# A change to a kernel

A Trainium2 kernel in raw Bass. Each change is traced through the code before it is run; then its result is given, and at the end why.

## The inputs

From the reference program:

~~~python
kernel_name = 'mk_adaln_ffn_d2_seqx_r4_9e93fd'
~~~

The reference program's inputs, by name, type and shape:

~~~text
x: float32 [32, 64, 1024]
cond_128: float32 [32, 128]
fside_S_0: float32 [64]
L0_cond_W0: float32 [128, 128]
L0_cond_b0: float32 [128]
L0_cond_W1: float32 [128, 128]
L0_cond_b1: float32 [128]
L0_cond_W2: float32 [128, 8]
L0_cond_b2: float32 [8]
L0_cond_weight: float32 [8, 64, 64, 1]
L0_cond_bias_k: float32 [8, 64]
L0_ffn_gate: float32 [8, 16]
L0_ffn_kernel: float32 [1024, 1024]
L0_ffn_bias: float32 [1024]
L0_ffn_lora_A: float32 [16, 32, 1024]
L0_ffn_lora_B: float32 [16, 1024, 32]
L0_ffn_lora_A_shared: float32 [32, 1024]
L0_ffn_lora_B_shared: float32 [1024, 32]
L1_cond_weight: float32 [64, 16, 9]
L1_cond_c_weight: float32 [64, 128]
L1_ffn_w12: float32 [2048, 1024]
L1_ffn_b12: float32 [2048]
L1_ffn_w3: float32 [1024, 1024]
L1_ffn_b3: float32 [1024]
~~~

## The kernel

This version passes the check below. Parts that the changes do not touch are left out, as marked.

~~~python
import numpy as np
import concourse.bass as bass
from concourse import mybir
from contextlib import ExitStack
F32 = mybir.dt.float32
F32R = mybir.dt.float32r
ALU = mybir.AluOpType
ACT = mybir.ActivationFunctionType
AX = mybir.AxisListType
P = 128
NB, NC, NL = 32, 64, 1024
ROWS = NB * NC
# ... lines 13 to 16 left out
NG, ROWS_G = 8, ROWS // 8
# ... lines 18 to 22 left out
PH, BLK = 8, NL // 8
# ... lines 24 to 26 left out
NJ = NL // P
def layered_kernel(nc, x, cond, fside, c0_w0, c0_b0, c0_w1, c0_b1, c0_w2, c0_b2, c0_weight, c0_bias_k,
# ... lines 29 to 37 left out
    c_dram = nc.dram_tensor("c_scratch", [2, P, 8, 256], F32).ap()
# ... lines 39 to 42 left out
    with ctx:
        BASE = -(-nc.sbuf_base // 64) * 64
        def at(name, shape, kb, dt=F32):
            return nc.alloc_sbuf_tensor_at(name, shape, dt, offset=BASE + int(kb * 1024))
        def sem(name):
            return ctx.enter_context(nc.semaphore(name))
# ... lines 49 to 76 left out
        raw = [at(f"raw{s}", [P, NL], k) for s, k in enumerate((199.75, 203.75, 90, 140))]
# ... lines 78 to 91 left out
        las_raw = at("las_raw", [RANK, NL], 186.25)
# ... lines 93 to 99 left out
        emb_s, emb_t = tiny("emb_s", [NB, ND]), tiny("emb_t", [ND, NB])
        cw_t, biask_s = tiny("cw_t", [ND, NC]), tiny("biask_s", [P, NC])
        fside_s = tiny("fside_s", [NB, NC])
        yb_c, cb_c = tiny("yb_c", [NB, NC]), tiny("cb_c", [NB, NC])
        h1_s, h2_s = tiny("h1_s", [P, NB]), tiny("h2_s", [P, NB])
        gate_c, warm = tiny("gate_c", [P, NG]), tiny("warm", [P, 1])
        m_r = [tiny(f"m{n}", [P, n]) for n in (64, 32, 16, 8)]
        w2_s, gate_t = tiny("w2_s", [P, NE]), tiny("gate_t", [NLORA, NG])
# ... lines 108 to 115 stand in the diff
        Alo = [at(f"w_a_lo{s}", [P, 2, PH, P], k, F32R) for s, k in enumerate((128, 152.25))]
        Sf = [at(f"w_s_f{s}", [P, 4, 4, P], k) for s, k in enumerate((136, 160.25))]
# ... lines 118 to 124 stand in the diff
        r_t = [at(f"r_t{s}", [P, NL], 199.75 + 4 * s) for s in range(2)]
        b3_s = at("b3_s", [P, NL], 90)
        QH = KT // 2
        UNITS = TILES // 2
        def operand(name, f_kb, hi_kb):
            return (at(f"w3_{name}_f", [P, QH, HALF], f_kb), at(f"w3_{name}_hi", [P, QH, HALF], hi_kb, F32R),
# ... lines 131 to 144 stand in the diff
        h_hi1 = [at(f"h_hi1{s}", [P, QH, P], (186.25, 180.25)[s], F32R) for s in range(2)]
        hs_hi = [at(f"hs_hi{s}", [P, 4, QH, P], (104, 168.25)[s], F32R) for s in range(2)]
        res = [at(f"res{s}", [P, 2, NL], 80 + 8 * s) for s in range(2)]
        ps = ctx.enter_context(nc.psum_tensor("ps", [P, 8 * HALF], F32))
# ... lines 149 to 159 left out
        w_free = sem("w_free")
# ... lines 161 to 190 left out
        la_gathered = sem("la_gathered")
# ... lines 192 to 195 left out
        u_mm = sem("u_mm")
        xb_made = sem("xb_made")
        x1_made = sem("x1_made")
        x1_stored = [sem(f"x1_stored{s}") for s in range(2)]
# ... lines 200 to 206 stand in the diff
        turned = sem("turned")
        a_stored, a_in = sem("a_stored"), sem("a_in")
        ws_made, w_hi_made, w_lo_made = sem("ws_made"), sem("w_hi_made"), sem("w_lo_made")
        g_mm = sem("g_mm")
# ... lines 211 to 219 left out
        h_loaded = [sem(f"h_loaded{s}") for s in range(2)]
# ... lines 221 to 240 left out
                eng.wait_ge(raw_free, n + 1 - len(POOL_WK))
        lb_raw = [at(f"lb_raw{s}", [P, NL], 144.25 + 4 * s) for s in range(2)] + [at(f"lb_raw{s}", [P, NL], 74 + 4 * s) for s in (2, 3)]
        LB_FIRST, LB_NEXT = (256, 96), 48
# ... lines 244 to 250 stand in the diff
        def prep_set(n):
            return 1 - n % 2 if n < HALF_UNITS else n % 2
        def block_of(u):
# ... lines 254 to 257 left out
        def lb_result(n):
            return bank(LB_BANKS[n]).rearrange("p (c q b) -> p c q b", c=2, q=PH)
        def lb_part(hl, n):
            m = LB_ORDER[n]
            return (lb_c[hl][m % 2][:, :].rearrange("p (c b q) -> p c q b", c=4, q=PH)
                    [:, 2 * (m // 2):2 * (m // 2) + 2])
        lb_w = lb_dram[0:NG].rearrange("g h (k o r) n -> h o k g r n", k=2, o=2)
# ... lines 265 to 275 left out
        def _(sp):
            def load_raw(n, src, rows=P):
                if n >= 4:
                    wait_slot(sp, n - 4)
                sp.dma_start(raw[n % 4][0:rows, :], src).then_inc(raw_in[n % 4], 16)
# ... lines 281 to 325 left out
            for hl in range(2):
                sp.dma_start(lb_dram[NG, hl], lbs_c[hl][:, :]).then_inc(lbs_stored, 16)
# ... lines 328 to 385 left out
            with sp.Fori(1, 3) as i:
                rows_of_x1(i)
            w12_v = w12.rearrange("(h m j b) l -> h j b m l", h=2, m=4, j=NJ, b=32)
# ... lines 389 to 408 stand in the diff
                if t >= 6:
                    sp.wait_ge(conv_mm, 2 * (t - 6) + 2)
                for part in range(2):
                    k0 = (part * 4 + PAD) % PH
# ... lines 413 to 418 stand in the diff
                rows = slice(half * ROWS // 2, (half + 1) * ROWS // 2)
                sp.dma_start(c_bias[:, rows], bias_dram[1, rows].partition_broadcast(P)).then_inc(c_bias_loaded[half], 16)
            sp.wait_ge(cb_stored, 16)
            load_c_bias(0)
            sp.wait_ge(y_mm, 2 * TILES)
            sp.wait_ge(xb_made, TILES)
            for s in range(2):
                sp.wait_ge(x1_stored[s], 128 * 2)
            for t in range(4):
# ... lines 428 to 447 stand in the diff
            store_c(0)
            store_c(1)
            load_x8(15)
            for k in range(2, 16):
                store_c(k)
            def load_c(blk, slot):
                sp.dma_start(cf[slot][:, :, :], c_dram[blk]).then_inc(c_back[blk], 16)
            def store_h(u):
                j, c0 = block_of(u), (u // HALF_UNITS) * 2 * HALF
# ... lines 457 to 467 left out
            def store_w3(k):
# ... lines 469 to 472 left out
                for i, op in enumerate((3, 4, 2, 6)):
# ... lines 474 to 477 left out
            def load_h(u, s):
                sp.dma_start(h_f[s][:, :, :, :].rearrange("p j t r -> p j (t r)"),
                             h_dram[:, :, ds(u * 2 * P, 2 * P)].rearrange("j p r -> p j r")).then_inc(h_loaded[s], 16)
            def load_res(u, s):
                for a in range(2):
                    sp.dma_start(res[s][:, a, :], r_dram[ds(u * 2 * P + a * P, P), :]).then_inc(res_loaded[s], 16)
            def gate_unit(u):
                if u + 1 < NJ - 2:
# ... lines 486 to 506 stand in the diff
                    sp.wait_ge(w3_stored, 7 * 16 * 4)
                    load_w3_op(0)
                    load_w3_op(1)
                if u == 14:
# ... lines 511 to 517 stand in the diff
                    load_w3_op(2)
                    load_w3_op(3)
                    for n, done in ((4, 3), (5, 4), (6, 5)):
                        sp.wait_ge(g_mm, 7 * u + done)
                        load_w3_op(n)
                    sp.wait_ge(g_mm, 7 * u + 6)
                    load_res(0, 0)
                    sp.wait_ge(g_mm, 7 * u + 7)
# ... lines 526 to 557 left out
        def _(pool):
# ... lines 559 to 574 left out
            def gather_la(g, s):
                for src, c0 in ((la_hi, 0), (la_lo, RANK)):
                    ins = pool.tensor_copy(la_g[s][:, :, c0:c0 + RANK], src[:, :, ds(g * RANK, RANK)].bitcast(F32))
                ins.then_inc(la_gathered, 1)
            for k in POOL_WK:
                pool.wait_ge(wk_hi_made, k + 1)
                pool.tensor_tensor(wk_lo[:, k, :], raw[k % 4][:, :], wk_hi[:, k, :], ALU.subtract).then_inc(wk_lo_pool, 1)
# ... lines 582 to 593 left out
            def x_plus_bias(slot, s):
                pool.tensor_tensor(blocks(x1_t[s]), x_in[slot][:, :].rearrange("p (b h q) -> p h q b", h=2, q=4), fb_v,
                                   ALU.add).then_inc(xb_made, 1)
# ... lines 597 to 622 left out
        def _(act):
            act.sem_inc(c_taken, 8)
            act.dma_start(w0_s[:, :], c0_w0).then_inc(cond_in, 16)
            with nc.allow_non_contiguous_dma(reason="a few columns of small arrays"):
                act.dma_start(b0_s[:, :], c0_b0.rearrange("(p a) -> p a", a=1)).then_inc(cond_in, 16)
                act.dma_start(b1_s[:, :], c0_b1.rearrange("(p a) -> p a", a=1)).then_inc(mlp_in, 16)
                act.dma_start(b2_s[:, :], c0_b2.partition_broadcast(NB)).then_inc(mlp_in, 16)
# ... lines 630 to 644 left out
            def wk_hi_part(k):
                n = raw_of(k)
                act.wait_ge(raw_in[n % 4], 16 * (n // 4 + 1))
                act.activation(wk_hi[:, k, :], raw[n % 4][:, :], ACT.Copy).then_inc(wk_hi_made, 1)
# ... lines 649 to 679 left out
            with nc.allow_non_contiguous_dma(reason="a few columns of small arrays"):
                act.dma_start(f_bias[:, :], f0_bias.partition_broadcast(P)).then_inc(fbias_in, 16)
                for m in range(4):
                    for h in range(2):
                        act.dma_start(b12_s[32 * m:32 * m + 32, h, :],
                                      b12.rearrange("(h m j b) -> h m b j", h=2, m=4, j=NJ)[h, m]).then_inc(b12_in, 16)
# ... lines 686 to 707 left out
            def a_hi(n, half):
                s = prep_set(n)
                if n < HALF_UNITS:
                    act.wait_ge(turned, 2 * n + half + 1)
                    src = Af[s]
                else:
                    act.wait_ge(a_in, 16 * (n - HALF_UNITS + 1))
                    src = raw2
                src, dst = (src[:, 0], Ahi[s][:, 0:8]) if half == 0 else (src[:, 1, 4:], Ahi[s][:, 8:])
                act.activation(dst, src, ACT.Copy).then_inc(w_hi_made, 1)
            def s_hi(n, part):
                s, two = prep_set(n), slice(2 * part, 2 * part + 2)
                act.wait_ge(ws_made, 4 * n + 3 + part)
                act.activation(Shi[s][:, two], Sf[s][:, two], ACT.Copy).then_inc(w_hi_made, 1)
# ... lines 722 to 725 left out
            act.wait_ge(c_taken, 8 + 8)
# ... lines 727 to 731 left out
            def part_copy(u, n):
                x, y = OUT_BANK["x"] + u % 2, OUT_BANK["y"] + u % 2
                act.wait_ge(g_mm, 7 * u + (1, 3, 4)[n])
                if n < 2 and u >= 2:
                    act.wait_ge((ha_stored, hb_stored)[n][u % 2], 16 * (u // 2))
                if n == 2:
                    act.wait_ge(h_made, 4 + 2 * u - 1)
                    if u == 0:
                        for s in range(4):
                            act.wait_ge(c_stored[s], 16 * 4)
                act.activation((s1[u % 2], s2[u % 2], s3)[n][:, :], bank((x, x, y)[n]), ACT.Copy).then_inc(part_copied, 1)
            def silu(u, n):
                act.wait_ge(part_added, 3 * u + (1, 3)[n])
                dst, j = (s1, s2)[n][u % 2], block_of(u)
                act.activation(dst[:, :], dst[:, :], ACT.Silu, bias=b12_s[:, 0, j:j + 1]).then_inc(silu_made, 1)
            def prep_in(u):
                if u < HALF_UNITS - 1:
                    return u + 1
# ... lines 750 to 764 stand in the diff
            act.wait_ge(c_taken, 8 + NB)
            for u in range(HALF_UNITS - 1):
# ... lines 767 to 779 stand in the diff
            c_hi_part(LO_B["b21"], HI_B["b21"])
            act.wait_ge(c_sum_made, 4 + 3)
            c_hi_part(LO_B["t2"], HI_B["t2"])
            silu(U7, 1)
            c_hi_part(LO_B["t3"], HI_B["t3"])
            act.wait_ge(g_mm, 7 * U7 + 6)
            c_hi_part(LO_B["b22"], HI_B["b22"])
            part_copy(U7 + 1, 0)
            act.wait_ge(c_sum_made, 4 + 4)
            c_hi_part(LO_B["t4"], HI_B["t4"])
            silu(U7 + 1, 0)
            part_copy(U7 + 1, 1)
            part_copy(U7 + 1, 2)
            silu(U7 + 1, 1)
            for u in range(HALF_UNITS + 1, GATE_UNITS - 1):
                gate_unit(u)
            def w3_hi_part(n, done):
                act.wait_ge(w3_in[n], 16)
                act.wait_ge(g_mm, 7 * (GATE_UNITS - 1) + done)
                act.activation(W3_OPS[n][1][:, :, :], W3_OPS[n][0][:, :, :], ACT.Copy).then_inc(w3_hi_made, 1)
            def h_hi_part(u, s, loaded):
                act.wait_ge(h_loaded[s], loaded)
                act.activation(h_hi0[s][:, :, :], h_f[s][:, :, 0, :], ACT.Copy).then_inc(h_hi_made, 1)
                act.activation(h_hi1[s][:, :, :], h_f[s][:, QH:, 1, :], ACT.Copy).then_inc(h_hi_made, 1)
# ... lines 804 to 808 left out
            act.wait_ge(g_mm, 7 * U15)
# ... lines 810 to 823 left out
            act.wait_ge(g_mm, 7 * GATE_UNITS)
# ... lines 825 to 831 left out
        def _(dve):
# ... lines 833 to 837 left out
            dve.sem_inc(x1_made, 2)
            dve.sem_inc(h_made, 4)
# ... lines 840 to 844 left out
            dve.tensor_copy(emb_t[:, :], bank(0)[:, 0:NB]).then_inc(emb_taken, 1)
            dve.wait_ge(gate_mm, 1)
            dve.tensor_copy(gate_c[:, :], bank(1)[:, 0:NG]).then_inc(gate_taken, 1)
            dve.wait_ge(gate_taken, 1)
            dve.tensor_tensor(gate_e[:, :, :], gate_c[:, :].unsqueeze(2).to_broadcast([P, NG, R8]),
                              m_r[-1][:, :].unsqueeze(1).to_broadcast([P, NG, R8]), ALU.mult).then_inc(gate_made, 1)
            def la_lo_part(n):
                dve.wait_ge(la_hi_made, n + 1)
                dve.tensor_tensor(la_lo[:, 2 * n:2 * n + 2, 0:NG * RANK], bank(LA_BANKS[n]).rearrange("p (a c) -> p a c", a=2),
                                  la_hi[:, 2 * n:2 * n + 2, 0:NG * RANK], ALU.subtract).then_inc(lora_taken, 1)
            def wk_lo_part(k):
                dve.wait_ge(wk_hi_made, k + 1)
                dve.tensor_tensor(wk_lo[:, k, :], raw[raw_of(k) % 4][:, :], wk_hi[:, k, :], ALU.subtract).then_inc(wk_lo_made, 1)
                dve.wait_ge(wk_lo_made, k + 1 - len(POOL_WK))
                dve.sem_inc(raw_free, 1)
# ... lines 860 to 885 left out
            dve.tensor_copy(yb_c[:, :], bank(0)[0:NB, 256:256 + NC]).then_inc(bias_made, 1)
            def add_bias(t, first=False):
                for h in range(2):
# ... lines 889 to 891 left out
                    dve.tensor_tensor(y_f[h][:, :].rearrange("p (k r) -> p k r", r=P),
                                      bank(h).rearrange("p (k r) -> p k r", r=P),
                                      y_bias[:, ds(t * P, P)].unsqueeze(1).to_broadcast([P, 4, P]), ALU.add).then_inc(y_taken, 1)
# ... lines 895 to 915 left out
            def take_x1(t, s):
                dve.wait_ge(u_mm, t + 5)
                dve.wait_ge(xb_made, t + 1)
                dve.tensor_tensor(blocks(x1_t[s]), bank(2 + 2 * s, 2).rearrange("p (b h q) -> p h q b", h=2, q=4),
                                  blocks(x1_t[s]), ALU.add).then_inc(x1_made, 1)
# ... lines 921 to 938 left out
            dve.tensor_tensor(la_lo[:, :, NG * RANK:], bank(3)[:, 0:KT * RANK].rearrange("p (k r) -> p k r", r=RANK),
                              la_hi[:, :, NG * RANK:], ALU.subtract).then_inc(las_lo_made, 1)
            la_lo_part(0)
            dve.wait_ge(bias_mm, 2)
            dve.tensor_tensor(cb_c[:, :], bank(2)[0:NB, NC:2 * NC], fside_s[:, :], ALU.add).then_inc(bias_made, 1)
# ... lines 944 to 947 left out
            dve.transpose(lbs_t[:, :].rearrange("p (b o q) -> p o q b", b=32, q=PH),
                          raw[RAW_LBS % 4][0:32, :].rearrange("p (o q r) -> p o q r", r=RANK, q=PH)).then_inc(lbs_turned, 1)
            dve.wait_ge(lbs_turned, 1)
            dve.sem_inc(raw_free, 1)
# ... lines 952 to 971 left out
            def residual(t, s, free):
# ... lines 973 to 975 left out
                dve.tensor_tensor(r_t[s][:, :].rearrange("p (b h q) -> p h q b", h=2, q=4), blocks(x1_t[s]),
                                  b3_s[:, :].rearrange("p (b h q) -> p h q b", h=2, q=4), ALU.add).then_inc(r_made, 1)
# ... lines 978 to 1005 left out
            take_x1(15, 1)
            residual(15, 1, 112)
            def turn_w12(n, half):
# ... lines 1009 to 1015 stand in the diff
                a, s = (Af[prep_set(n)] if n < HALF_UNITS else raw2), Sf[prep_set(n)]
                if n >= HALF_UNITS:
                    dve.wait_ge(a_in, 16 * (n - HALF_UNITS + 1))
                a11, a12, a21, a22 = a[:, 0, 0:4], a[:, 0, 4:], a[:, 1, 0:4], a[:, 1, 4:]
                dve.tensor_tensor(s[:, 0], a21, a22, ALU.add).then_inc(ws_made, 1)
                dve.tensor_tensor(s[:, 2], a11, a21, ALU.subtract).then_inc(ws_made, 1)
                dve.wait_ge(ws_made, 4 * n + 1)
                dve.tensor_tensor(s[:, 1], s[:, 0], a11, ALU.subtract).then_inc(ws_made, 1)
                dve.wait_ge(ws_made, 4 * n + 3)
                dve.tensor_tensor(s[:, 3], a12, s[:, 1], ALU.subtract).then_inc(ws_made, 1)
            def s_lo(n, part):
                s, two = prep_set(n), slice(2 * part, 2 * part + 2)
                dve.wait_ge(ws_made, 4 * n + 4)
                dve.wait_ge(w_hi_made, 4 * n + 3 + part)
                dve.tensor_tensor(Slo[s][:, two], Sf[s][:, two], Shi[s][:, two], ALU.subtract).then_inc(w_lo_made, 1)
            def a_lo(n, half):
                s = prep_set(n)
                dve.wait_ge(w_hi_made, 4 * n + 1 + half)
                if n < NJ - 2:
                    dve.wait_ge(a_stored, 16 * (n + 1))
                src = Af[s] if n < HALF_UNITS else raw2
                if half == 0:
                    ins = dve.tensor_tensor(Alo[s][:, 0], src[:, 0], Ahi[s][:, 0:8], ALU.subtract)
                else:
                    ins = dve.tensor_tensor(Alo[s][:, 1, 4:], src[:, 1, 4:], Ahi[s][:, 8:], ALU.subtract)
                ins.then_inc(w_lo_made, 1)
            sums = [0]
            def c_sum(dst, a, b):
                dve.tensor_tensor(cf[dst][:, :, :].rearrange("p b e -> p (b e)"), cf[a][:, :, :].rearrange("p b e -> p (b e)"),
                                  cf[b][:, :, :].rearrange("p b e -> p (b e)"), ALU.subtract).then_inc(c_sum_made, 1)
                sums[0] += 1
                dve.wait_ge(c_sum_made, sums[0])
            def c_lo_part(f, hi, lo, his):
                dve.wait_ge(c_hi_made, his)
                dve.tensor_tensor(cr[lo][:, :, :].rearrange("p b e -> p (b e)"), cf[f][:, :, :].rearrange("p b e -> p (b e)"),
                                  cr[hi][:, :, :].rearrange("p b e -> p (b e)"), ALU.subtract).then_inc(c_lo_made, 1)
            def take_half(b, half, dst):
                src = bank(b % 8).rearrange("p (g q o) -> p q g o", g=GRP, q=PH)[:, 4 * half:4 * half + 4]
                return dve.tensor_tensor(dst.rearrange("p (q g o) -> p q g o", q=4, g=GRP), src,
                                         c_bias[:, b * NC:(b + 1) * NC].rearrange("p (g o) -> p g o", g=GRP)
                                         .unsqueeze(1).to_broadcast([P, 4, GRP, CG]), ALU.add)
            def take_c(b):
                dve.wait_ge(conv_mm, b + 1)
                blk, r = b // 8, b % 8
                take_half(b, 0, cf[(0, 9, 14, 15)[blk]][:, r, :])
                if blk < 2:
                    take_half(b, 1, cf[(2, 10)[blk]][:, r, :]).then_inc(c_taken, 1)
                    return
                k = b - 16
# ... lines 1065 to 1115 stand in the diff
                x, y, w = [OUT_BANK[b] + u % 2 for b in "xyw"]
                dve.wait_ge(g_mm, 7 * u + (2, 5, 6)[n])
                dve.wait_ge(part_copied, 3 * u + (1, 3, 3)[n])
                dst = (s1[u % 2], s3, s2[u % 2])[n]
                dve.tensor_tensor(dst[:, :], bank((w, x, y)[n]), dst[:, :], ALU.add).then_inc(part_added, 1)
            def hidden_b(u):
                j = block_of(u)
                dve.wait_ge(silu_made, 2 * u + 2)
                dve.scalar_tensor_tensor(out=s2[u % 2][:, :], in0=s3[:, :], scalar=b12_s[:, 1, j:j + 1], in1=s2[u % 2][:, :],
                                         op0=ALU.add, op1=ALU.mult).then_inc(h_made, 1)
            def hidden_a(u):
                j = block_of(u)
                dve.wait_ge(g_mm, 7 * u + 7)
                dve.wait_ge(silu_made, 2 * u + 1)
                dve.scalar_tensor_tensor(out=s1[u % 2][:, :], in0=bank(OUT_BANK["x"] + u % 2), scalar=b12_s[:, 1, j:j + 1],
                                         in1=s1[u % 2][:, :], op0=ALU.add, op1=ALU.mult).then_inc(h_made, 1)
            dve.wait_ge(b12_in, 16 * 8)
            for u in range(HALF_UNITS - 1):
                if u:
                    hidden_a(u - 1)
                turn_w12(u + 1, 0)
                turn_w12(u + 1, 1)
                part_add(u, 0)
                weight_sums(u + 1)
                s_lo(u + 1, 0)
                s_lo(u + 1, 1)
                a_lo(u + 1, 0)
                part_add(u, 1)
                a_lo(u + 1, 1)
                part_add(u, 2)
# ... lines 1146 to 1152 stand in the diff
            dve.wait_ge(g_mm, 7 * U7 + 3)
            dve.wait_ge(c_back[1], 16)
            c_sum(LO_B["t3"], LO_B["b22"], 15)
            c_sum(LO_B["t2"], LO_B["b22"], LO_B["t1"])
            part_add(U7, 1)
            dve.wait_ge(c_back[0], 16)
            c_sum(LO_B["t4"], LO_B["b21"], LO_B["t2"])
            part_add(U7, 2)
            c_lo_part(LO_B["b21"], HI_B["b21"], LO_B["b21"], 7 + 3)
            hidden_b(U7)
            hidden_a(U7)
            c_lo_part(LO_B["t2"], HI_B["t2"], LO_B["t2"], 7 + 4)
            c_lo_part(LO_B["t1"], HI_B["t1"], LO_B["t1"], 7 + 2)
            part_add(U7 + 1, 0)
            c_lo_part(LO_B["t3"], HI_B["t3"], LO_B["t3"], 7 + 5)
            c_lo_part(LO_B["b22"], HI_B["b22"], LO_B["b22"], 7 + 6)
# ... lines 1169 to 1172 left out
            def turn_w3(k, s):
                dve.wait_ge(w3_raw_in, 8 * 16 * (k + 1))
                dve.transpose(w3_t[s][:, :, :].rearrange("p q (m b) -> p q m b", m=4),
                              w3_raw[s][:, :].rearrange("p (m q a) -> p q m a", m=4, q=NJ)).then_inc(w3_turned, 1)
            def w3_sums(k, part):
                b11, b21 = w3_t[0][:, 0:QH, :], w3_t[0][:, QH:, :]
                b12, b22 = w3_t[1][:, 0:QH, :], w3_t[1][:, QH:, :]
                t1, t3, t2, t4 = [w3_d[n][:, :, :] for n in range(4)]
                if part == 0:
                    dve.wait_ge(w3_turned, 2 * k + 2)
                    dve.tensor_tensor(t1, b12, b11, ALU.subtract).then_inc(w3_sum_made, 1)
                    dve.tensor_tensor(t3, b22, b12, ALU.subtract).then_inc(w3_sum_made, 1)
                else:
                    dve.wait_ge(w3_sum_made, 4 * k + 1)
                    dve.tensor_tensor(t2, b22, t1, ALU.subtract).then_inc(w3_sum_made, 1)
                    dve.wait_ge(w3_sum_made, 4 * k + 3)
                    dve.tensor_tensor(t4, b21, t2, ALU.subtract).then_inc(w3_sum_made, 1)
            for u in range(HALF_UNITS + 1, GATE_UNITS - 1):
# ... lines 1191 to 1209 stand in the diff
                dve.wait_ge(w3_hi_made, n + 1)
                dve.tensor_tensor(W3_OPS[n][2][:, :, :], W3_OPS[n][0][:, :, :], W3_OPS[n][1][:, :, :],
                                  ALU.subtract).then_inc(w3_lo_made, 1)
            def h_sums(u, s):
                a11, a12 = h_f[s][:, 0:QH, 0, :], h_f[s][:, QH:, 0, :]
                a21, a22 = h_f[s][:, 0:QH, 1, :], h_f[s][:, QH:, 1, :]
                s1, s2, s3, s4 = [hs_f[s][:, n] for n in range(4)]
                dve.tensor_tensor(s1, a21, a22, ALU.add).then_inc(hs_made, 1)
                dve.tensor_tensor(s3, a11, a21, ALU.subtract).then_inc(hs_made, 1)
                dve.wait_ge(hs_made, u * 4 + 1)
                dve.tensor_tensor(s2, s1, a11, ALU.subtract).then_inc(hs_made, 1)
                dve.wait_ge(hs_made, u * 4 + 3)
                dve.tensor_tensor(s4, a12, s2, ALU.subtract).then_inc(hs_made, 1)
            def h_lo_tile0(u, s):
                dve.wait_ge(hs_made, u * 4 + 4)
                dve.wait_ge(h_hi_made, u * 4 + 1)
                dve.tensor_tensor(h_lo[s][:, :, 0, :], h_f[s][:, :, 0, :], h_hi0[s][:, :, :], ALU.subtract).then_inc(h_lo_made, 1)
            def h_lo_tile1(u, s):
                dve.wait_ge(h_hi_made, u * 4 + 2)
                dve.tensor_tensor(h_lo[s][:, QH:, 1, :], h_f[s][:, QH:, 1, :], h_hi1[s][:, :, :], ALU.subtract).then_inc(h_lo_made, 1)
            def h_lo_sums(u, s, n):
                dve.wait_ge(h_hi_made, u * 4 + 3 + n)
                part = slice(2 * n, 2 * n + 2)
                dve.tensor_tensor(hs_lo[s][:, part, :, :], hs_f[s][:, part, :, :], hs_hi[s][:, part, :, :],
                                  ALU.subtract).then_inc(h_lo_made, 1)
            ADDS = (("x", 0, 0), ("w", 0, 0), ("x", 0, 1), ("y", 1, 1), ("x", 1, 1), ("y", 0, 1), ("x", 1, 0))
            PARTIAL = {1: 0, 4: 3, 5: 2}
            def add(u, s, n, loaded=None):
                b, a, half = ADDS[n]
                if n == 0:
                    dve.wait_ge(res_loaded[s], loaded)
                if n in PARTIAL:
                    dve.wait_ge(out_made, u * 7 + PARTIAL[n] + 1)
                dve.wait_ge(o_mm, u * 7 + n + 1)
                cols = res[s][:, a, half * HALF:(half + 1) * HALF]
                dve.tensor_tensor(cols, bank(OUT_BANK[b] + s), cols, ALU.add).then_inc(out_made, 1)
            U15 = GATE_UNITS - 1
            hidden_a(U15 - 1)
            dve.wait_ge(h_loaded[0], 16)
            h_sums(0, 0)
            h_lo_tile0(0, 0)
            h_lo_tile1(0, 0)
            part_add(U15, 0)
            w3_lo_part(0)
            w3_lo_part(1)
            w3_lo_part(2)
            part_add(U15, 1)
            h_lo_sums(0, 0, 0)
            h_lo_sums(0, 0, 1)
            part_add(U15, 2)
            w3_lo_part(3)
            hidden_b(U15)
# ... lines 1262 to 1270 stand in the diff
                add(u, s, 2)
                h_lo_tile0(u + 1, 1 - s)
                add(u, s, 3)
                h_lo_tile1(u + 1, 1 - s)
                add(u, s, 4)
                h_lo_sums(u + 1, 1 - s, 0)
# ... lines 1277 to 1283 stand in the diff
                rest_of_unit(u, s, loaded)
            def u_loaded(u, s):
                return (u - s) * 16 + 32
# ... lines 1287 to 1289 left out
            for n in range(7):
                add(UNITS - 1, 1, n, 16 * UNITS)
        @block.tensor
        def _(pe):
            pe.sem_inc(u_mm, 4)
            def mm(o, l, r, start, stop):
                return pe.matmul(o, l, r, start=start, stop=stop)
            def products(o, l_hi, l_lo, r_hi, r_lo, first, last):
                for n, (l, r) in enumerate(((l_hi, r_hi), (l_hi, r_lo), (l_lo, r_hi))):
                    for dst, src in zip(o, r):
# ... lines 1300 to 1312 left out
            pe.transpose(bank(0)[:, 0:NB], emb_s[:, :], ident[0:NB, 0:NB]).then_inc(cond_t, 1)
# ... lines 1314 to 1317 left out
            mm(bank(1)[:, 0:NG], sel[:, :], gate_t[:, :], True, True).then_inc(gate_mm, 1)
# ... lines 1319 to 1322 left out
            mm(bank(0)[0:NB, 128:136], h2_s[:, :], w2_s[:, :], True, True).then_inc(lg_mm, 1)
            pe.wait_ge(att_made, 1)
            pe.transpose(bank(0)[:, 160:160 + NB], att[:, :, :].rearrange("b e c -> b (e c)"), ident[0:NB, 0:NB]).then_inc(att_mm, 1)
# ... lines 1326 to 1340 left out
            mm(bank(0)[0:NB, 256:256 + NC], att_s[:, 0, 0, :], biask_s[:, :], True, True).then_inc(bias_mm, 1)
# ... lines 1342 to 1350 left out
            def conv_bias():
                pe.wait_ge(setup_chain, 7)
                mm(bank(2)[0:NB, NC:2 * NC], emb_t[:, :], cw_t[:, :], True, True).then_inc(bias_mm, 1)
# ... lines 1354 to 1381 left out
            def z_group(g, s, first=False):
                pe.wait_ge(la_gathered, g + 1)
# ... lines 1384 to 1482 left out
            def convolve(b):
# ... lines 1484 to 1488 left out
                pe.wait_ge(c_taken, b + 1)
# ... lines 1490 to 1497 left out
            def gate_product(o, left, slots, name, first):
# ... lines 1499 to 1505 left out
                last.then_inc(g_mm, 1)
            def gate_unit(u, s, par, slots, n=None, c_first=None):
# ... lines 1508 to 1512 left out
                def c_ready(k):
                    if c_first is not None:
                        pe.wait_ge(c_lo_made, c_first + k)
                if n is not None:
                    pe.wait_ge(w_lo_made, n * 4 + 4)
                pe.wait_ge(h_made, u * 2 + 2)
                c_ready(1)
                if c_first == 0:
                    pe.wait_ge(c_taken, 8 + 25)
# ... lines 1522 to 1528 stand in the diff
                gate_product(x, w2, slots, "t2", False)
                c_ready(4)
                gate_product(y, w1, slots, "t1", True)
                c_ready(5)
# ... lines 1533 to 1538 stand in the diff
                pe.wait_ge(part_added, u * 3 + 2)
                gate_product(x, a22, slots, "t4", False)
            gate_unit(0, 1, 0, (LO_A, HI_A), 0, 0)
            with pe.Fori(0, HALF_UNITS // 2 - 1) as i:
                for k in (1, 2):
                    gate_unit(i * 2 + k, k - 1, k % 2, (LO_A, HI_A), i * 2 + k)
            gate_unit(7, 0, 1, (LO_A, HI_A), 7)
            gate_unit(8, 0, 0, (LO_B, HI_B), None, 7)
            gate_unit(9, 1, 1, (LO_B, HI_B))
            with pe.Fori(HALF_UNITS // 2 + 1, HALF_UNITS) as i:
                for k in range(2):
                    gate_unit(i * 2 + k, k, k, (LO_B, HI_B), i * 2 + k - 2)
            def out_product(o, left, right, first):
                for k in range(QH):
                    (l_hi, l_lo), (r_hi, r_lo) = left(k), (right[1][:, k, :], right[2][:, k, :])
                    for n, (l, r) in enumerate(((l_hi, r_hi), (l_hi, r_lo), (l_lo, r_hi))):
# ... lines 1555 to 1612 left out
~~~

## The check

Each version is built for the chip and then run in the instruction-level simulator with its race detector on. The run must end, and the outputs must be finite and agree with the reference within bounds. A version can fail by a data race, a semaphore race, a deadlock, NaN or inf, wrong values, a read of memory that it has not written, or a refusal by the build. The simulator fills memory that was never written with NaN and refuses most reads of bytes that still belong to an earlier tile.

## Change 1, to the kernel above

~~~diff
--- before.py
+++ after.py
@@ -108,8 +108,9 @@
         b0_s, b1_s, b2_s = tiny("b0_s", [P, 1]), tiny("b1_s", [P, 1]), tiny("b2_s", [NB, NE])
         lg, ex, att = tiny("lg", [NB, NE]), tiny("ex", [NB, NE]), tiny("att", [NB, NE, NPART])
         nmax, esum, rsum = tiny("nmax", [NB, 1]), tiny("esum", [NB, 1]), tiny("rsum", [NB, 1])
-        cf = [at(f"cf{n}", [P, 8, 256], 8 * n) for n in range(16)]
-        cr = [at(f"cr{n}", [P, 8, 256], 8 * n, F32R) for n in range(16)]
+        SLOT_KB = [8 * n for n in range(16)] + [199.75]
+        cf = [at(f"cf{n}", [P, 8, 256], k) for n, k in enumerate(SLOT_KB)]
+        cr = [at(f"cr{n}", [P, 8, 256], k, F32R) for n, k in enumerate(SLOT_KB)]
         x8 = [at(f"x8_{s}", [P, 2 * GRP, BLK + 1], 128 + 4.03125 * s) for s in range(6)]
         c_st = [at(f"c_st{s}", [P, 256], 194.25 + s) for s in range(4)]
         Af = [at(f"w_a_f{s}", [P, 2, PH, P], k) for s, k in enumerate((128, 152.25))]
@@ -118,7 +119,8 @@
         Slo = [at(f"w_s_lo{s}", [P, 4, 4, P], k, F32R) for s, k in enumerate((136, 160.25))]
         Shi = [at(f"w_s_hi{s}", [P, 4, 4, P], k, F32R) for s, k in enumerate((144, 168.25))]
         Ahi = [at(f"w_a_hi{s}", [P, 12, P], k, F32R) for s, k in enumerate((182.25, 176.25))]
-        raw2 = at("w_a_raw", [P, 2, PH, P], 199.75)
+        raw2 = at("w_a_raw", [P, 2, PH, P], 24)
+        raw_first = [at(f"raw_first{s}", [P, NL], 64 + 4 * s) for s in range(2)]
         s1 = [at(f"s1_{s}", [P, HALF], (190.25, 188.25)[s]) for s in range(2)]
         s2 = [at(f"s2_{s}", [P, HALF], (192.25, 194.25)[s]) for s in range(2)]
         s3 = at("s3", [P, HALF], 196.25)
@@ -131,14 +133,14 @@
                     at(f"w3_{name}_lo", [P, QH, HALF], f_kb, F32R))
         B11, B21 = operand("b11", 0, 112), operand("b21", 16, 72)
         T2, T1 = operand("t2", 128, 8), operand("t1", 144, 40)
-        T3, B22 = operand("t3", 48, 24), operand("b22", 56, 32)
+        T3, B22 = operand("t3", 48, 199.75), operand("b22", 56, 32)
         T4 = operand("t4", 120, 96)
         W3_OPS = (B11, B21, T2, T1, T3, B22, T4)
         w3_raw = [at(f"w3_raw{s}", [P, NL], 4 * s) for s in range(2)]
         w3_t = [at(f"w3_t{s}", [P, NJ, P], 16 + 4 * s) for s in range(2)]
         w3_d = [at(f"w3_d{s}", [P, QH, P], 2 * s) for s in range(4)]
-        h_f = [at(f"h_f{s}", [P, NJ, 2, P], (199.75, 152.25)[s]) for s in range(2)]
-        h_lo = [at(f"h_lo{s}", [P, NJ, 2, P], (199.75, 152.25)[s], F32R) for s in range(2)]
+        h_f = [at(f"h_f{s}", [P, NJ, 2, P], (24, 152.25)[s]) for s in range(2)]
+        h_lo = [at(f"h_lo{s}", [P, NJ, 2, P], (24, 152.25)[s], F32R) for s in range(2)]
         hs_f = [at(f"hs_f{s}", [P, 4, QH, P], (136, 160.25)[s]) for s in range(2)]
         hs_lo = [at(f"hs_lo{s}", [P, 4, QH, P], (136, 160.25)[s], F32R) for s in range(2)]
         h_hi0 = [at(f"h_hi0{s}", [P, NJ, P], (182.25, 176.25)[s], F32R) for s in range(2)]
@@ -200,7 +202,7 @@
         pads_made = sem("pads_made")
         x8_loaded = [sem(f"x8_loaded{s}") for s in range(6)]
         conv_mm = sem("conv_mm")
-        c_taken, c_staged = sem("c_taken"), sem("c_staged")
+        c_taken = sem("c_taken")
         c_stored = [sem(f"c_stored{s}") for s in range(4)]
         c_back = [sem(f"c_back{n}") for n in range(2)]
         c_sum_made, c_hi_made, c_lo_made = sem("c_sum_made"), sem("c_hi_made"), sem("c_lo_made")
@@ -244,7 +246,7 @@
         HALF_UNITS, GATE_UNITS, PREPS = NJ, 2 * NJ, 2 * NJ - 2
         PRODUCTS = ("b11", "b21", "t2", "t1", "t3", "b22", "t4")
         LO_A, HI_A = dict(zip(PRODUCTS, (12, 13, 4, 6, 8, 10, 0))), dict(zip(PRODUCTS, (1, 3, 5, 7, 9, 11, 2)))
-        LO_B, HI_B = dict(zip(PRODUCTS, (14, 1, 5, 3, 4, 12, 8))), dict(zip(PRODUCTS, (13, 9, 6, 7, 15, 10, 11)))
+        LO_B, HI_B = dict(zip(PRODUCTS, (14, 1, 5, 16, 4, 12, 8))), dict(zip(PRODUCTS, (13, 9, 6, 7, 15, 10, 11)))
         W_BLOCK = list(range(NJ)) + [7, 6, 0, 1, 2, 3, 4, 5]
         def unit_set(u):
             return 1 - u % 2 if u < HALF_UNITS else u % 2
@@ -389,20 +391,20 @@
             w3_v = w3.rearrange("(c m b) l -> c b m l", c=NJ, m=4, b=32)
             def load_w12(n):
                 for half in range(2):
-                    if n:
+                    if n > 1:
                         sp.wait_ge(w_free, 2 * n + half - 1)
                     for q in range(4):
-                        dst = raw[half][32 * q:32 * q + 32, :].rearrange("b (m l) -> b m l", m=4)
+                        dst = (raw if n else raw_first)[half][32 * q:32 * q + 32, :].rearrange("b (m l) -> b m l", m=4)
                         sp.dma_start(dst, w12_v[half, n, :, :, 256 * q:256 * q + 256]).then_inc(w_in[half], 16)
             def store_a(n):
                 sp.wait_ge(turned, 2 * n + 2)
                 sp.dma_start(a_dram[n], Af[prep_set(n)][:, :, :, :].rearrange("p h q m -> p (h q m)")).then_inc(a_stored, 16)
             def load_a(n):
                 if n == HALF_UNITS:
-                    sp.wait_ge(w_free, 2 * HALF_UNITS)
+                    sp.wait_ge(g_mm, 7 * HALF_UNITS - 5)
                     sp.wait_ge(a_stored, 16 * (NJ - 2))
                 else:
-                    sp.wait_ge(w_lo_made, 4 * n)
+                    sp.wait_ge(w_lo_made, 4 * n - 2)
                 sp.dma_start(raw2[:, :, :, :].rearrange("p h q m -> p (h q m)"), a_dram[n - HALF_UNITS]).then_inc(a_in, 16)
             def load_x8(t):
                 s = t % 6
@@ -413,6 +415,8 @@
                     sp.dma_start(x8[s][part * P // 2:(part + 1) * P // 2, :, :].rearrange("p n e -> p (n e)"),
                                  x8_dram[k0:k0 + 4, :, t * 2 * GRP:(t + 1) * 2 * GRP, :].rearrange("k c n e -> (k c) (n e)")
                                  ).then_inc(x8_loaded[s], 16)
+            sp.wait_ge(la_gathered, NG)
+            load_w12(0)
             store_x1(TILES - 4, 0, TILES - 1)
             store_x1(TILES - 3, 1, TILES)
             def load_c_bias(half):
@@ -428,20 +432,22 @@
                 load_x8(t)
             store_x1(TILES - 2, 0, TILES + 1)
             store_x1(TILES - 1, 1, TILES + 2)
-            load_c_bias(1)
             for s in range(2):
                 sp.wait_ge(x1_stored[s], 128 * TILES // 2)
             load_x8(4)
             load_x8(5)
+            def store_c(k):
+                sp.wait_ge(c_taken, 8 + 16 + k + 1)
+                sp.dma_start(c_dram[k // 8, :, k % 8, :], c_st[k % 4][:, :]).then_inc(c_stored[k % 4], 16)
+            for t in range(6, 9):
+                load_x8(t)
+            store_a(0)
+            load_x8(9)
+            load_c_bias(1)
+            for t in range(10, 12):
+                load_x8(t)
             for s in range(2):
                 sp.wait_ge(r_stored[s], 16 * TILES // 2)
-            load_w12(0)
-            def store_c(k):
-                sp.wait_ge(c_staged, k + 1)
-                sp.dma_start(c_dram[k // 8, :, k % 8, :], c_st[k % 4][:, :]).then_inc(c_stored[k % 4], 16)
-            for t in range(6, 12):
-                load_x8(t)
-            store_a(0)
             load_w12(1)
             for t in range(12, 15):
                 load_x8(t)
@@ -486,21 +492,20 @@
                     store_a(u + 1)
                 if u + 2 < HALF_UNITS:
                     load_w12(u + 2)
-                if u == HALF_UNITS - 2:
-                    load_a(HALF_UNITS)
                 if u == HALF_UNITS - 1:
                     sp.wait_ge(g_mm, 7 * u + 1)
                     for s in range(4):
                         sp.wait_ge(c_stored[s], 16 * 4)
                     load_c(1, LO_B["b22"])
                     load_c(0, LO_B["b21"])
+                    load_a(HALF_UNITS)
                 if u == HALF_UNITS:
                     sp.wait_ge(g_mm, 7 * u)
                     load_w3_raw(0)
+                if 9 <= u <= 13:
+                    load_a(u)
                 if 9 <= u <= 12:
                     store_w3(u - 9)
-                if 9 <= u <= 13:
-                    load_a(u)
                 if 9 <= u <= 11:
                     load_w3_raw(u - 8)
                 if u == 13:
@@ -511,7 +516,7 @@
                     for s in range(2):
                         sp.wait_ge(ha_stored[s], 16 * HALF_UNITS // 2)
                         sp.wait_ge(hb_stored[s], 16 * HALF_UNITS // 2)
-                    sp.wait_ge(w_lo_made, 4 * PREPS)
+                    sp.wait_ge(w_lo_made, 4 * PREPS - 2)
                     load_h(0, 0)
                 if u == 15:
                     sp.wait_ge(g_mm, 7 * u)
@@ -750,15 +755,27 @@
                 return u - 1 if HALF_UNITS < u < GATE_UNITS - 1 else None
             def gate_unit(u):
                 n = prep_in(u)
+                if u > HALF_UNITS:
+                    act.wait_ge(g_mm, 7 * u)
+                    if n is not None:
+                        a_hi(n, 0)
+                        a_hi(n, 1)
+                    part_copy(u, 0)
+                    if n is not None:
+                        s_hi(n, 0)
+                        s_hi(n, 1)
+                    part_copy(u, 1)
+                    silu(u, 0)
+                    part_copy(u, 2)
+                    silu(u, 1)
+                    return
                 part_copy(u, 0)
-                if n is not None:
-                    a_hi(n, 0)
-                    a_hi(n, 1)
+                a_hi(n, 0)
+                a_hi(n, 1)
+                part_copy(u, 1)
                 silu(u, 0)
-                part_copy(u, 1)
-                if n is not None:
-                    s_hi(n, 0)
-                    s_hi(n, 1)
+                s_hi(n, 0)
+                s_hi(n, 1)
                 part_copy(u, 2)
                 silu(u, 1)
             act.wait_ge(b12_in, 16 * 8)
@@ -767,13 +784,12 @@
                 gate_unit(u)
             U7 = HALF_UNITS - 1
             part_copy(U7, 0)
-            silu(U7, 0)
             act.wait_ge(g_mm, 7 * U7 + 2)
             c_hi_part(14, HI_B["b11"])
             part_copy(U7, 1)
+            silu(U7, 0)
+            part_copy(U7, 2)
             act.wait_ge(c_sum_made, 4 + 1)
-            act.wait_ge(g_mm, 7 * U7 + 4)
-            part_copy(U7, 2)
             c_hi_part(LO_B["t1"], HI_B["t1"])
             act.wait_ge(c_back[0], 16)
             act.wait_ge(g_mm, 7 * U7 + 5)
@@ -1009,7 +1025,7 @@
                 dve.wait_ge(w_in[half], 64 * (n + 1))
                 dst = Af[prep_set(n)][:, half]
                 dve.transpose(dst.rearrange("p q (m b) -> p q m b", m=4),
-                              raw[half][:, :].rearrange("p (m a q) -> p q m a", m=4, q=PH)).then_inc(turned, 1)
+                              (raw if n else raw_first)[half][:, :].rearrange("p (m a q) -> p q m a", m=4, q=PH)).then_inc(turned, 1)
                 dve.wait_ge(turned, 2 * n + half + 1)
                 dve.sem_inc(w_free, 1)
             def weight_sums(n):
@@ -1065,51 +1081,58 @@
                 if k >= 4:
                     dve.wait_ge(c_stored[k % 4], 16 * (k // 4))
                 take_half(b, 1, c_st[k % 4][:, :]).then_inc(c_taken, 1)
-                dve.wait_ge(c_taken, 8 + b + 1)
-                dve.sem_inc(c_staged, 1)
             dve.wait_ge(xb_made, TILES)
             dve.wait_ge(u_mm, TILES + 4)
             dve.wait_ge(c_bias_loaded[0], 16)
-            for b in range(8):
-                take_c(b)
+            take_c(0)
             turn_w12(0, 0)
+            take_c(1)
+            take_c(2)
+            turn_w12(0, 1)
+            take_c(3)
+            take_c(4)
+            weight_sums(0)
+            take_c(5)
+            take_c(6)
+            s_lo(0, 0)
+            take_c(7)
+            s_lo(0, 1)
             take_c(8)
-            turn_w12(0, 1)
+            a_lo(0, 0)
             take_c(9)
-            weight_sums(0)
+            a_lo(0, 1)
             take_c(10)
             take_c(11)
-            s_lo(0, 0)
-            s_lo(0, 1)
+            c_lo_part(0, HI_A["b11"], LO_A["b11"], 1)
             take_c(12)
-            c_lo_part(0, HI_A["b11"], LO_A["b11"], 1)
             take_c(13)
             c_lo_part(2, HI_A["b21"], LO_A["b21"], 2)
             take_c(14)
-            a_lo(0, 0)
-            a_lo(0, 1)
             take_c(15)
             dve.wait_ge(c_taken, 8 + 16)
             dve.wait_ge(c_bias_loaded[1], 16)
             c_sum(LO_A["t3"], 10, 9)
             take_c(16)
+            take_c(17)
             c_sum(LO_A["t1"], 9, 0)
-            take_c(17)
             take_c(18)
+            take_c(19)
             c_sum(LO_A["t2"], 10, LO_A["t1"])
-            take_c(19)
             take_c(20)
-            c_sum(LO_A["t4"], 2, LO_A["t2"])
             take_c(21)
             take_c(22)
-            c_lo_part(LO_A["t2"], HI_A["t2"], LO_A["t2"], 5)
+            c_sum(LO_A["t4"], 2, LO_A["t2"])
             take_c(23)
             take_c(24)
+            c_lo_part(LO_A["t2"], HI_A["t2"], LO_A["t2"], 5)
             take_c(25)
+            take_c(26)
             c_lo_part(LO_A["t1"], HI_A["t1"], LO_A["t1"], 3)
-            for b in range(26, 32):
+            take_c(27)
+            take_c(28)
+            c_lo_part(LO_A["t3"], HI_A["t3"], LO_A["t3"], 4)
+            for b in range(29, NB):
                 take_c(b)
-            c_lo_part(LO_A["t3"], HI_A["t3"], LO_A["t3"], 4)
             c_lo_part(10, HI_A["b22"], LO_A["b22"], 7)
             c_lo_part(LO_A["t4"], HI_A["t4"], LO_A["t4"], 6)
             def part_add(u, n):
@@ -1146,7 +1169,6 @@
                 hidden_b(u)
             U7 = HALF_UNITS - 1
             hidden_a(U7 - 1)
-            dve.wait_ge(g_mm, 7 * U7 + 2)
             c_sum(LO_B["t1"], 15, 14)
             part_add(U7, 0)
             c_lo_part(14, HI_B["b11"], LO_B["b11"], 7 + 1)
@@ -1191,19 +1213,18 @@
                 n, k = u - 1, (u - 9 if u <= 12 else None)
                 hidden_a(u - 1)
                 weight_sums(n)
+                a_lo(n, 0)
+                a_lo(n, 1)
+                s_lo(n, 0)
+                part_add(u, 0)
+                s_lo(n, 1)
                 if k is not None:
                     turn_w3(k, 0)
-                part_add(u, 0)
+                    turn_w3(k, 1)
+                    w3_sums(k, 0)
+                part_add(u, 1)
                 if k is not None:
-                    turn_w3(k, 1)
-                s_lo(n, 0)
-                s_lo(n, 1)
-                if k is not None:
-                    w3_sums(k, 0)
                     w3_sums(k, 1)
-                a_lo(n, 0)
-                part_add(u, 1)
-                a_lo(n, 1)
                 part_add(u, 2)
                 hidden_b(u)
             def w3_lo_part(n):
@@ -1262,9 +1283,20 @@
             hidden_a(U15)
             add(0, 0, 0, 32)
             w3_lo_part(4)
+            w3_lo_part(5)
             add(0, 0, 1)
-            w3_lo_part(5)
+            add(0, 0, 2)
             w3_lo_part(6)
+            add(0, 0, 3)
+            dve.wait_ge(h_loaded[1], 16)
+            h_sums(1, 1)
+            add(0, 0, 4)
+            h_lo_tile0(1, 1)
+            add(0, 0, 5)
+            h_lo_tile1(1, 1)
+            h_lo_sums(1, 1, 0)
+            add(0, 0, 6)
+            h_lo_sums(1, 1, 1)
             def rest_of_unit(u, s, loaded):
                 dve.wait_ge(h_loaded[1 - s], loaded)
                 h_sums(u + 1, 1 - s)
@@ -1277,7 +1309,6 @@
                 add(u, s, 5)
                 h_lo_sums(u + 1, 1 - s, 1)
                 add(u, s, 6)
-            rest_of_unit(0, 0, 16)
             def out_unit(u, s, loaded):
                 add(u, s, 0, u_loaded(u, s))
                 add(u, s, 1)
@@ -1522,7 +1553,7 @@
                 gate_product(x, a11, slots, "b11", True)
                 c_ready(2)
                 if c_first == 0:
-                    pe.wait_ge(c_taken, 8 + NB)
+                    pe.wait_ge(c_taken, 8 + 29)
                 gate_product(w, a12, slots, "b21", True)
                 c_ready(3)
                 pe.wait_ge(part_copied, u * 3 + 1)
@@ -1533,6 +1564,8 @@
                 pe.wait_ge(part_copied, u * 3 + 2)
                 gate_product(x, w3_, slots, "t3", False)
                 c_ready(6)
+                if c_first == 0:
+                    pe.wait_ge(c_taken, 8 + NB)
                 pe.wait_ge(part_copied, u * 3 + 3)
                 gate_product(y, w4, slots, "b22", False)
                 c_ready(7)
~~~

### Trace

**Step 1, hunks in order.**
- SLOT_KB adds a 17th slot at 199.75 KB to `cf` and `cr`.
- `raw2` moves to 24 KB (slot 3). `raw_first` appears at 64 and 68 KB (slot 8).
- The T3 hi operand moves to 199.75. `h_f0` and `h_lo0` move to 24.
- `c_staged` is deleted.
- In `LO_B`, the fourth name of PRODUCTS is t1, and it moves from slot 3 to 16.
- `load_w12` uses `raw_first` for n=0 and has no `w_free` wait for n=1. The `load_a` waits change.
- SP issues `load_w12(0)` earlier behind `la_gathered`. `load_c_bias(1)` and `store_a(0)` move. `store_c` waits on `c_taken`.
- SP moves `load_a(8)` to u=7, puts `load_a` before `store_w3`, and shortens the wait of `load_h(0, 0)`.
- ACT reorders `gate_unit` and unit 7.
- DVE interleaves `take_c` with prep 0, drops a `g_mm` wait, reorders units 9 to 14 and unrolls out unit 0.
- PE waits `8 + 29` before the w bank and `8 + NB` before b22.

**Step 2, raw_first.** Writer: `load_w12(0)`, four DMAs per half, 64 on `w_in[half]`. Reader: `turn_w12(0, half)`, which waits 64. The bytes 64 to 72 KB become `cf[8]` at `c_sum(LO_A["t3"], 10, 9)`, later on DVE and after the `turned` wait inside `turn_w12`. Earlier tenants are in omitted lines; `sp.wait_ge(la_gathered, NG)` is the only printed guard.

**Step 3, can w12(1) mix with w12(0) on w_in?** `load_w12(1)` follows `store_a(0)`, which waits `turned >= 2`, so both DVE waits for 64 are already met. Its target is `raw[0:2]` (199.75 to 207.75), shared with `r_t`; the `r_stored` waits stand directly before it. For n=2 the `w_free` values are 3 and 4, matching the turns of n=1.

**Step 4, SP against PE and DVE.** `load_x8(8)` needs conv_mm 6. Convolve 5 needs c_taken 6, covered by the initial 8. `store_a(0)` needs both turns, which sit before `take_c(3)`. `load_x8(9)` needs conv_mm 8. `load_c_bias(1)` comes next, and DVE wants it only after `take_c(15)`. `load_x8(11)` needs conv_mm 12, so c_taken 12, so `take_c(3)`. No cycle. `load_x8(14)` needs conv_mm 18, so `take_c(9)`, behind `a_lo(0, 0)`, which needs a_stored 16 from the already issued `store_a(0)`.

**Step 5, does s_lo(0, 0) block ACT?** It waits `w_hi_made >= 3` before `take_c(7)`. ACT has `act.wait_ge(c_taken, 8 + 8)`, met only by `take_c(7)`. If the first `a_hi` and `s_hi` calls followed that wait, the two engines would hang. The calls are in lines 722 to 725 or 727 to 731, both left out. Four lines lie between the end of `s_hi` and the wait, enough for the four prep calls, but this cannot be closed from print. It remains a deadlock risk.

**Step 6, earlier use of set 1.** `turn_w12(0, 0)` writes Af[1] at 152.25 after `take_c(0)`, no longer behind all of x1_stored. If x1_t lay there it would race. `load_x8(4)` and `load_x8(5)` (144.1 to 152.2 KB) are what wait for the full x1_stored, which suggests x1_t lies below 152.25. Its declaration is left out.

**Step 7, c_staged removal.** `take_c(16 + k)` brings c_taken to 8+17+k, and `store_c(k)` waits exactly `8 + 16 + k + 1`. The increment is on the instruction that writes `c_st`. Reuse still waits `c_stored`.

**Step 8, PSUM for unit 0.** c_taken 8+25 frees bank 0, and 8+29 frees banks 0 to 4. The y bank is first written by t1, before the new `8 + NB` wait. With x, y, w at 0, 2, 4, t1 needs `take_c(26)`, which 8+29 covers. OUT_BANK is left out, and the chosen count 29 fits w=4. The c_lo order b11, b21, t2, t1, t3, b22, t4 matches `c_ready(1..7)`.

**Step 9, slots at unit 7.** Slot 3 is HI_A b21, the second product; `load_a(8)` waits 7*8-5 = 51 = 49+2. t1 now goes to slot 16, free once `turn_w12(7)` has read raw, earlier on DVE. That justifies dropping the DVE wait for 51. ACT writes HI_B t1 to slot 7, HI_A t1, needing g_mm 53. The removed explicit wait is covered by `part_copy(U7, 2)`, which waits 7*7+4. The t3 sum into slot 4 and the t2 sum into slot 5 follow the wait for 52. The t4 sum into slot 8 follows `part_add(U7, 1)`, waiting 54.

**Step 10, raw2 reuse.** From n=8, both `a_lo` come before `s_lo`. Prep 8 starts at 32, and its `a_lo` calls make 34; `load_a(9)` waits 34. `load_h(0, 0)` waits 54 = 52+2, when `a_lo(13, 1)` is done. `weight_sums` came earlier on DVE and its last op is awaited by `s_lo(12..)` style waits only. Correction: for prep 13 the guard is that DVE is a strict FIFO with a pipeline flush, and the `a_lo` completions follow the sums' reads.

**Step 11, units 9 to 14.** At u=9 ACT waits g_mm 63, so unit 8 (set 0) is finished before Ahi[0] changes. DVE has `hidden_a(8)`, also 63. `s_lo(n, 0)` needs `s_hi(n, 0)`, behind `part_copy(u, 0)` at 7u+1. `part_add(u, 0)` then releases `silu(u, 0)`. `part_copy(u, 2)` needs 7u+4, and `part_add(u, 1)` needs part_copied 3u+3. PE's t4 needs part_added 3u+2. The chain advances. SP's `load_a(u)` waits for `a_lo`, which precedes `turn_w3`, so putting it first closes no loop. Units 0 to 6: `silu(u, 0)` follows `part_add(u, 0)`, which DVE issues before `s_lo`. No loop.

**Step 12, slots in phase B.** LO_B and HI_B use 1, 4 to 16; 0, 2 and 3 stay free for w3_raw, w3_t and raw2. T3 hi at 199.75 replaces LO_B t1, exactly the role slot 3 had. The top remains 207.75 KB, as `raw[1]` already had.

**Step 13, out unit 0.** The adds keep order 0 to 6, so out_made counts hold. `w3_lo_part(6)` comes after `add(0, 0, 2)`, which should need only the third product. The h_lo order is tile0, tile1, sums 0, sums 1, as in `rest_of_unit`.

**Step 14, weighing.** No printed line yields a fault. The riskiest access is the early prep 0: a hang if ACT converts after its c_taken wait, or a race if an unseen buffer shares 64 to 72 or 152 to 182 KB. The guards in print are `sp.wait_ge(la_gathered, NG)` for raw_first and `sp.wait_ge(r_stored[s], ...)` before `load_w12(1)`. For the moved raw2, `sp.wait_ge(g_mm, 7 * HALF_UNITS - 5)` closes it. The forecast is a pass, with deadlock next and a data race after it.

Verdict before the run: it passes the check (chance of passing: 72 in 100).

### Result

The version passed the check. It also gave the right result on a Trainium2 chip.

## Why change 1 passed

A near version failed with a data race:

~~~text
RaceCondition: Single-core race (core 0)
WRITE(w_a_hi0_188) without proper synchronization with prior op READ(w_a_hi0_188) which is PE instruction #2184, but this WRITE is only synchronized with PE instructions through #2182.
Prior Instruction I-5366 :  PE Matmult out=[dt.float32@ps_set:[[4096, 128], [1, 512]]] in=[dt.float32r@cr8_159_set:[[2048, 128], [256, 8], [1, 64]], dt.float32r@w_a_hi0_188_set+1024:[[1536, 128], [1, 128]]] start_tensor_calc=False stop_tensor_calc=False tile_size=(128, 128) tile_position=(0, 0) 
[cut]
~~~

From that version to this one:

~~~diff
--- before.py
+++ after.py
@@ -757,4 +757,5 @@
                 n = prep_in(u)
                 if u > HALF_UNITS:
+                    act.wait_ge(g_mm, 7 * u)
                     if n is not None:
                         a_hi(n, 0)
~~~

The place where it breaks most easily is the early `a_hi` in ACT's `gate_unit(u)` for u above `HALF_UNITS`. Before the change, `part_copy(u, 0)` stood ahead of it and waited for g_mm 7u+1, so every product of unit u-1 had finished. The change puts `a_hi(n, 0)` and `a_hi(n, 1)` first.

Their own wait is on `a_in`. The `load_a` behind it waits for `w_lo_made`, or, for n=8, for g_mm 51 and `a_stored`, which is far short of the last product of unit 8 (g_mm 63). ACT's last earlier link to PE is `silu(u-1, 1)`, through `part_add(u-1, 2)`, which waits only for 7(u-1)+6. The seventh product, t4 with a22, would stay open. The line `act.wait_ge(g_mm, 7 * u)` covers it.

The near version lacks exactly this line. Its message gives a read of `w_a_hi0` at +1024, which is index 8 (8 x 128), the part that `a_hi(n, 1)` writes. The other operand is `cr8`, the slot of LO_B t4. The write was ordered only through PE #2182, while the read is #2184. The message cuts the writer and the unit. Likely it is `a_hi` of an even n, so u is 9, 11 or 13, against the t4 of unit u-1.

The rule, from the code and the message: an overwrite of a matmul operand needs a wait that covers its last reader.

The trace in hindsight. Step 11 decided it: "At u=9 ACT waits g_mm 63, so unit 8 (set 0) is finished before Ahi[0] changes".

Step 10 is false in "awaited by `s_lo(12..)` style waits only": `s_hi(n, 1)` on ACT also waits `ws_made` 4n+4.

Step 14 ranked early prep 0 as the riskiest access and left this wait out of its list.

Steps 2, 5, 6 and 8 rested on left-out lines, and step 13's product need was a guess. The pass settles, for the simulator, the hang doubted in step 5, the x1_t overlap in step 6 and the bank doubt in step 8. The chip run gave the right result as well.

To carry over. When a conversion that overwrites a matmul operand is moved ahead of a copy whose wait had covered it, check that a wait for the last product reading that operand now stands before the conversion.
